# Attention stage: rotary sum moved to GpSimd with a two-slot scratch, and the tensor and scalar engines' work reordered within each unit

A Trainium2 kernel in raw Bass, reviewed for correctness before it was run.

## The reference

~~~python
import numpy as np
import jax
import jax.numpy as jnp
def _softmax(x, axis=-1):
    return jax.nn.softmax(x, axis=axis)
def _gelu(x):
    return jax.nn.gelu(x, approximate=True)
def _silu(x):
    return jax.nn.silu(x)
def _sigmoid(x):
    return jax.nn.sigmoid(x)
def _layernorm(x, axis=-1, eps=1e-05):
    m = jnp.mean(x, axis=axis, keepdims=True)
    v = jnp.var(x, axis=axis, keepdims=True)
    return (x - m) / jnp.sqrt(v + eps)
def _scatter_add(tgt, idx, src, axis=0):
    return tgt.at[idx].add(src)
def _segment_sum(src, seg, n):
    return jax.ops.segment_sum(src, seg, n)
kernel_name = 'mk_hybrid_d1_jaxref_r8_5693bb'
def setup_inputs(seed: int=0):
    np.random.seed(seed)
    _w = jnp.asarray
    def _L0_attn_a_setup():
        import jax, jax.numpy as jnp
        import numpy as np
        NUM_HEADS = 16
        FOCUS_FACTOR = 1.6
        HEAD_REGION = {0: 0, 1: 1, 2: 2}
        def _region_multipliers(seq_len: int, num_heads: int, factor: float) -> jnp.ndarray:
            first_end = max(1, seq_len // 3)
            second_end = max(first_end + 1, 2 * seq_len // 3)
            pos = jnp.arange(seq_len)
            regions = [pos < first_end, (pos >= first_end) & (pos < second_end), pos >= second_end]
            mult = np.ones((num_heads, seq_len), dtype=np.float32)
            mult = jnp.asarray(mult)
            for h, r in HEAD_REGION.items():
                if h < num_heads:
                    mult = mult.at[h].set(1.0 + (factor - 1.0) * regions[r].astype(jnp.float32))
            return mult
        key = jax.random.key(seed)
        k1, k2, k3, k4, k5 = jax.random.split(key, 5)
        B, S, D = (2, 256, 128)
        return {'hidden_states': jax.random.normal(k1, (B, S, D), dtype=jnp.float32), 'c_attn_w': jax.random.normal(k2, (D, 3 * D), dtype=jnp.float32) * 0.02, 'c_attn_b': jax.random.normal(k3, (3 * D,), dtype=jnp.float32) * 0.02, 'c_proj_w': jax.random.normal(k4, (D, D), dtype=jnp.float32) * 0.02, 'c_proj_b': jax.random.normal(k5, (D,), dtype=jnp.float32) * 0.02}
    _L0_attn_a_in = _L0_attn_a_setup()
    def _L0_attn_b_setup():
        import jax, jax.numpy as jnp
        import numpy as np
        HIDDEN = 128
        N_HEADS = 16
        D_HEAD = HIDDEN // N_HEADS
        def _rope(q, k):
            B, H, N, d = q.shape
            inv_freq = 1.0 / 10000.0 ** (jnp.arange(0, d, 2, dtype=jnp.float32) / d)
            pos = jnp.arange(N, dtype=jnp.float32)
            thetas = pos[:, None] * inv_freq[None, :]
            cos, sin = (jnp.cos(thetas), jnp.sin(thetas))
            def rot(x):
                xp = x.reshape(B, H, N, d // 2, 2)
                xx, xy = (xp[..., 0], xp[..., 1])
                rx = xx * cos - xy * sin
                ry = xx * sin + xy * cos
                return jnp.stack([rx, ry], axis=-1).reshape(B, H, N, d)
            return (rot(q), rot(k))
        key = jax.random.key(seed)
        ks = jax.random.split(key, 9)
        B, N, Hd = (4, 256, HIDDEN)
        s = 1.0 / np.sqrt(Hd)
        return {'x': jax.random.normal(ks[0], (B, N, Hd), jnp.float32), 'Wq': jax.random.normal(ks[1], (Hd, Hd), jnp.float32) * s, 'bq': jax.random.normal(ks[2], (Hd,), jnp.float32) * 0.02, 'Wk': jax.random.normal(ks[3], (Hd, Hd), jnp.float32) * s, 'bk': jax.random.normal(ks[4], (Hd,), jnp.float32) * 0.02, 'Wv': jax.random.normal(ks[5], (Hd, Hd), jnp.float32) * s, 'bv': jax.random.normal(ks[6], (Hd,), jnp.float32) * 0.02, 'Wo': jax.random.normal(ks[7], (Hd, Hd), jnp.float32) * s, 'bo': jax.random.normal(ks[8], (Hd,), jnp.float32) * 0.02}
    _L0_attn_b_in = _L0_attn_b_setup()
    def _L0_ffn_setup():
        import jax, jax.numpy as jnp
        import numpy as np
        D_IN, D_HID = (128, 512)
        def _ternary(key, shape):
            return jax.random.randint(key, shape, -1, 2).astype(jnp.float32)
        def _tlin(x, w, s):
            return jnp.einsum('bsi,oi->bso', x, w) * s
        key = jax.random.key(seed)
        ks = jax.random.split(key, 12)
        inv = lambda fan: 1.0 / np.sqrt(fan).astype(np.float32)
        return {'x': jax.random.normal(ks[0], (4, 256, D_IN), dtype=jnp.float32), 'w1_w': _ternary(ks[1], (D_HID, D_IN)), 'w1_s': jax.random.uniform(ks[2], (D_HID,), dtype=jnp.float32) * inv(D_IN), 'w2_w': _ternary(ks[3], (D_HID, D_IN)), 'w2_s': jax.random.uniform(ks[4], (D_HID,), dtype=jnp.float32) * inv(D_IN), 'h1_w': _ternary(ks[5], (D_HID, D_HID)), 'h1_s': jax.random.uniform(ks[6], (D_HID,), dtype=jnp.float32) * inv(D_HID), 'h2_w': _ternary(ks[7], (D_HID, D_HID)), 'h2_s': jax.random.uniform(ks[8], (D_HID,), dtype=jnp.float32) * inv(D_HID), 'w3_w': _ternary(ks[9], (D_IN, D_HID)), 'w3_s': jax.random.uniform(ks[10], (D_IN,), dtype=jnp.float32) * inv(D_HID)}
    _L0_ffn_in = _L0_ffn_setup()
    _d = {'L0_attn_a_hidden_states': _L0_attn_a_in['hidden_states'], 'L0_attn_a_c_attn_w': _L0_attn_a_in['c_attn_w'], 'L0_attn_a_c_attn_b': _L0_attn_a_in['c_attn_b'], 'L0_attn_a_c_proj_w': _L0_attn_a_in['c_proj_w'], 'L0_attn_a_c_proj_b': _L0_attn_a_in['c_proj_b'], 'L0_attn_b_Wq': _L0_attn_b_in['Wq'], 'L0_attn_b_bq': _L0_attn_b_in['bq'], 'L0_attn_b_Wk': _L0_attn_b_in['Wk'], 'L0_attn_b_bk': _L0_attn_b_in['bk'], 'L0_attn_b_Wv': _L0_attn_b_in['Wv'], 'L0_attn_b_bv': _L0_attn_b_in['bv'], 'L0_attn_b_Wo': _L0_attn_b_in['Wo'], 'L0_attn_b_bo': _L0_attn_b_in['bo'], 'L0_ffn_w1_w': _L0_ffn_in['w1_w'], 'L0_ffn_w1_s': _L0_ffn_in['w1_s'], 'L0_ffn_w2_w': _L0_ffn_in['w2_w'], 'L0_ffn_w2_s': _L0_ffn_in['w2_s'], 'L0_ffn_h1_w': _L0_ffn_in['h1_w'], 'L0_ffn_h1_s': _L0_ffn_in['h1_s'], 'L0_ffn_h2_w': _L0_ffn_in['h2_w'], 'L0_ffn_h2_s': _L0_ffn_in['h2_s'], 'L0_ffn_w3_w': _L0_ffn_in['w3_w'], 'L0_ffn_w3_s': _L0_ffn_in['w3_s']}
    _x0 = _d['L0_attn_a_hidden_states']
    _d['L0_attn_a_hidden_states'] = jax.random.normal(jax.random.fold_in(jax.random.key(seed), 1), (16, 512, 128), dtype=_x0.dtype)
    del _x0
    return _d
def reference(L0_attn_a_hidden_states, L0_attn_a_c_attn_w, L0_attn_a_c_attn_b, L0_attn_a_c_proj_w, L0_attn_a_c_proj_b, L0_attn_b_Wq, L0_attn_b_bq, L0_attn_b_Wk, L0_attn_b_bk, L0_attn_b_Wv, L0_attn_b_bv, L0_attn_b_Wo, L0_attn_b_bo, L0_ffn_w1_w, L0_ffn_w1_s, L0_ffn_w2_w, L0_ffn_w2_s, L0_ffn_h1_w, L0_ffn_h1_s, L0_ffn_h2_w, L0_ffn_h2_s, L0_ffn_w3_w, L0_ffn_w3_s):
    def _L0_attn_a_ref(hidden_states, c_attn_w, c_attn_b, c_proj_w, c_proj_b):
        import jax, jax.numpy as jnp
        import numpy as np
        NUM_HEADS = 16
        FOCUS_FACTOR = 1.6
        HEAD_REGION = {0: 0, 1: 1, 2: 2}
        def _region_multipliers(seq_len: int, num_heads: int, factor: float) -> jnp.ndarray:
            first_end = max(1, seq_len // 3)
            second_end = max(first_end + 1, 2 * seq_len // 3)
            pos = jnp.arange(seq_len)
            regions = [pos < first_end, (pos >= first_end) & (pos < second_end), pos >= second_end]
            mult = np.ones((num_heads, seq_len), dtype=np.float32)
            mult = jnp.asarray(mult)
            for h, r in HEAD_REGION.items():
                if h < num_heads:
                    mult = mult.at[h].set(1.0 + (factor - 1.0) * regions[r].astype(jnp.float32))
            return mult
        B, S, D = hidden_states.shape
        H = NUM_HEADS
        hd = D // H
        qkv = hidden_states @ c_attn_w + c_attn_b
        q, k, v = jnp.split(qkv, 3, axis=-1)
        def _reshape(x):
            return x.reshape(B, S, H, hd).transpose(0, 2, 1, 3)
        q, k, v = (_reshape(q), _reshape(k), _reshape(v))
        scores = jnp.einsum('bhqd,bhkd->bhqk', q, k) / jnp.sqrt(jnp.float32(hd))
        causal = jnp.tril(jnp.ones((S, S), dtype=bool))
        mask_value = jnp.finfo(scores.dtype).min
        scores = jnp.where(causal[None, None], scores, mask_value)
        attn = jax.nn.softmax(scores, axis=-1)
        mult = _region_multipliers(S, H, FOCUS_FACTOR)
        scaled = attn * mult[None, :, None, :]
        scaled = scaled / jnp.sum(scaled, axis=-1, keepdims=True)
        div_heads = jnp.zeros((H,), dtype=bool)
        for h in HEAD_REGION:
            if h < H:
                div_heads = div_heads.at[h].set(True)
        attn = jnp.where(div_heads[None, :, None, None], scaled, attn)
        out = jnp.einsum('bhqk,bhkd->bhqd', attn, v)
        out = out.transpose(0, 2, 1, 3).reshape(B, S, D)
        out = out @ c_proj_w + c_proj_b
        return out
    def _L0_attn_b_ref(x, Wq, bq, Wk, bk, Wv, bv, Wo, bo):
        import jax, jax.numpy as jnp
        import numpy as np
        HIDDEN = 128
        N_HEADS = 16
        D_HEAD = HIDDEN // N_HEADS
        def _rope(q, k):
            B, H, N, d = q.shape
            inv_freq = 1.0 / 10000.0 ** (jnp.arange(0, d, 2, dtype=jnp.float32) / d)
            pos = jnp.arange(N, dtype=jnp.float32)
            thetas = pos[:, None] * inv_freq[None, :]
            cos, sin = (jnp.cos(thetas), jnp.sin(thetas))
            def rot(x):
                xp = x.reshape(B, H, N, d // 2, 2)
                xx, xy = (xp[..., 0], xp[..., 1])
                rx = xx * cos - xy * sin
                ry = xx * sin + xy * cos
                return jnp.stack([rx, ry], axis=-1).reshape(B, H, N, d)
            return (rot(q), rot(k))
        B, N, _ = x.shape
        H, d = (N_HEADS, D_HEAD)
        q = (x @ Wq.T + bq).reshape(B, N, H, d).transpose(0, 2, 1, 3)
        k = (x @ Wk.T + bk).reshape(B, N, H, d).transpose(0, 2, 1, 3)
        v = (x @ Wv.T + bv).reshape(B, N, H, d).transpose(0, 2, 1, 3)
        q, k = _rope(q, k)
        scores = jnp.einsum('bhnd,bhmd->bhnm', q, k) / jnp.sqrt(jnp.asarray(d, x.dtype))
        attn = jax.nn.softmax(scores, axis=-1)
        out = jnp.einsum('bhnm,bhmd->bhnd', attn, v)
        out = out.transpose(0, 2, 1, 3).reshape(B, N, H * d)
        return out @ Wo.T + bo
    def _L0_ffn_ref(x, w1_w, w1_s, w2_w, w2_s, h1_w, h1_s, h2_w, h2_s, w3_w, w3_s):
        import jax, jax.numpy as jnp
        import numpy as np
        D_IN, D_HID = (128, 512)
        def _ternary(key, shape):
            return jax.random.randint(key, shape, -1, 2).astype(jnp.float32)
        def _tlin(x, w, s):
            return jnp.einsum('bsi,oi->bso', x, w) * s
        h = jax.nn.silu(_tlin(x, w1_w, w1_s)) * _tlin(x, w2_w, w2_s)
        h = jax.nn.gelu(_tlin(h, h1_w, h1_s), approximate=False)
        h = jax.nn.gelu(_tlin(h, h2_w, h2_s), approximate=False)
        return _tlin(h, w3_w, w3_s)
    x = L0_attn_a_hidden_states
    x = x + _L0_attn_a_ref(_layernorm(x, axis=-1), L0_attn_a_c_attn_w, L0_attn_a_c_attn_b, L0_attn_a_c_proj_w, L0_attn_a_c_proj_b)
    x = x + _L0_ffn_ref(_layernorm(x, axis=-1), L0_ffn_w1_w, L0_ffn_w1_s, L0_ffn_w2_w, L0_ffn_w2_s, L0_ffn_h1_w, L0_ffn_h1_s, L0_ffn_h2_w, L0_ffn_h2_s, L0_ffn_w3_w, L0_ffn_w3_s)
    x = x + _L0_attn_b_ref(_layernorm(x, axis=-1), L0_attn_b_Wq, L0_attn_b_bq, L0_attn_b_Wk, L0_attn_b_bk, L0_attn_b_Wv, L0_attn_b_bv, L0_attn_b_Wo, L0_attn_b_bo)
    x = x + _L0_ffn_ref(_layernorm(x, axis=-1), L0_ffn_w1_w, L0_ffn_w1_s, L0_ffn_w2_w, L0_ffn_w2_s, L0_ffn_h1_w, L0_ffn_h1_s, L0_ffn_h2_w, L0_ffn_h2_s, L0_ffn_w3_w, L0_ffn_w3_s)
    return x
_drawn_inputs = setup_inputs
def setup_inputs(seed=0):
    import zlib
    import numpy as np
    out = dict(_drawn_inputs(seed))
    spreads = {}
    factors = {}
    for name, (base, spread) in spreads.items():
        noise = np.random.default_rng([zlib.crc32(name.encode()), seed]).standard_normal(out[name].shape)
        drawn = base * np.exp(spread * noise) if base else spread * noise
        out[name] = jnp.asarray(drawn.astype(out[name].dtype))
    for name, factor in factors.items():
        out[name] = (out[name] * factor).astype(out[name].dtype)
    return out
~~~

## The kernel before

This version passed the check below.

Parts that the change does not touch are left out, as marked.

~~~python
from contextlib import ExitStack
import concourse.bass as bass
import numpy as np
from concourse import mybir
F32 = mybir.dt.float32
F32R = mybir.dt.float32r
I32 = mybir.dt.int32
BF16 = mybir.dt.bfloat16
ALU = mybir.AluOpType
ACT = mybir.ActivationFunctionType
AX = mybir.AxisListType
P = 128
B = 16
S = 512
D = 128
H = 16
HD = D // H
T = S // P
F = 512
FT = F // P
EPS = 1e-5
FOCUS = 1.6
FOCUS_HEADS = 3
SCALE = float(HD) ** -0.5
PAIRS = H // 2
HALF = PAIRS // 2
GROUPS = H // 4
TERMS = 6
KROWS = TERMS * HD
AUG_AT = 2 * KROWS
AUG = 2
UNITS = GROUPS * T
MAXES = PAIRS * T
MASKED = -1.0e30
W_AT = {"a": 0, "b": F, "h1": 2 * F, "h2": 2 * F + FT * F, "out": 2 * F + 2 * FT * F}
W_COLS = W_AT["out"] + FT * D
W_PIECES = [("prob0", "h1", FT * F), ("prob1", "h2", FT * F), ("o_raw", "a", F), ("o_raw", "b", F), ("o_raw", "out", FT * D)]
def count(per, b, more=0):
    return per * b + more
def wait(eng, sem, value):
    if isinstance(value, int) and value <= 0:
        return
    eng.wait_ge(sem, value)
def wait_apart(eng, s, sem, value):
    if isinstance(value, int):
        wait(eng, sem, value)
        return
    eng.wait_ge(sem, value)
    eng.sem_inc(s["waited"], 1)
def program(nc, a, out):
    ctx = ExitStack()
    with ctx:
        def sb(name, shape, dt=F32):
            return ctx.enter_context(nc.sbuf_tensor(name, shape, dt))
        def sem(name):
            return ctx.enter_context(nc.semaphore(name))
        def dram(name, shape, dt):
            return nc.dram_tensor(name, shape, dt, kind="Internal").ap()
# ... lines 59 to 70 left out
        ps = [ctx.enter_context(nc.psum_tensor(f"ps{i}", [P, 512], F32)) for i in range(2)]
        m["ps_misc"], m["ps_out"] = ps
        m["ps_score"] = ctx.enter_context(nc.psum_tensor("ps_score", [P, 2, 512], F32))
        m["ps_max"] = ctx.enter_context(nc.psum_tensor("ps_max", [P, 4, 512], F32))
# ... lines 75 to 89 left out
        for stage in (lambda sem: attention(nc, sem, m, a, "a", causal=True),
# ... lines 91 to 94 left out
            stage(lambda name: own.append(nc.alloc_semaphore(name=name)) or own[-1])
# ... lines 96 to 150 left out
def norm_stats(dve, m, s, b, first=None):
    wait(dve, s["xhat"], b)
    if first is not None:
        first()
# ... lines 155 to 161 left out
def norm_rstd(pool, m, s, b):
    wait_apart(pool, s, s["mv"], b + 1)
    pool.tensor_scalar(m["var"][:], m["mv"][:, :, 1], EPS, None, ALU.add).then_inc(s["var"], 1)
    pool.wait_ge(s["var"], b + 1)
    wait(pool, s["xhat"], b)
    pool.tensor_tensor(m["rstd"][:], m["var"][:], m["half"][:], ALU.pow).then_inc(s["rstd"], 1)
def norm_apply(dve, m, s, b):
    dve.wait_ge(s["rstd"], b + 1)
    wait(dve, s["xT_ps"], b)
    for t in range(T):
        last = dve.tensor_scalar(m["xhat"][:, t, :], m["x"][:, b, t, :], m["mv"][:, t, 0:1],
                                 m["rstd"][:, t:t + 1], ALU.subtract, ALU.mult)
    last.then_inc(s["xhat"], 1)
def attention(nc, sem, m, a, tag, causal):
    w = a[tag]
    rotary = not causal
    names = ("loads", "w_raw", "w_hi", "w_lo", "w_rest", "focus", "ones", "stats", "mv", "var", "rstd", "xhat", "biased", "xT_ps", "xT", "q_ps", "q_main", "qr_ps",
             "q_turn", "q", "k_ps", "k_main", "kr_ps", "k_turn", "k", "v_ps", "v", "v_aug", "qh", "qr", "qm", "parts", "stored_q", "stored_k",
             "half0", "half1", "max_ps", "max", "nmh", "nm", "nm_ps0", "nm_ps1", "nm_row0", "nm_row1",
             "nm_out", "aug0", "aug1", "score", "prob", "pv", "o_raw", "o_out", "den", "rden", "rden_out",
             "o_in", "r_in", "oT", "proj", "resid")
    s = {n: sem(f"{tag}_{n}") for n in names}
    s["waited"] = m["waited"]
    own = ExitStack()
    def sb(name, shape, dt=F32):
        return own.enter_context(nc.sbuf_tensor(f"{tag}_{name}", shape, dt))
    m["xT"] = sb("xT", [P, S])
    m["weights"] = sb("weights", [P, 6, P])
    m["bias_col"] = sb("bias_col", [P, 4])
    m["bias_row"] = sb("bias_row", [P, 2, D])
    m["rope"] = sb("rope", [P, 4, S])
    m["stack_q"] = [sb(f"stack_q{c}", [P, PAIRS, S], BF16) for c in range(2)]
    m["v_aug"] = [sb(f"v_aug{c}", [P, T, H, HD + 1]) for c in range(2)]
    m["v"] = sb("v", [P, T, D])
    m["qf"] = sb("qf", [P, 2, S])
    m["turned"] = sb("turned", [P, S])
    m["rest"] = sb("rest", [P, S])
    m["parts"] = sb("parts", [P, 2, 3, S], BF16)
    m["prob"] = [sb(f"prob{c}", [P, 4, S]) for c in range(2)]
    m["negmax"] = sb("negmax", [P, T, 2, PAIRS])
    m["nm_parts"] = sb("nm_parts", [P, T, 2, 2, 2, HALF], BF16)
    m["nm_rows"] = sb("nm_rows", [2 * 2 * HALF, 2, S], BF16)
    m["o_raw"] = sb("o_raw", [P, GROUPS, S])
    m["den"] = sb("den", [P, H * S // P])
    m["rden"] = sb("rden", [P, H * S // P])
    m["o_num"] = sb("o_num", [P, S])
    m["o_rden"] = sb("o_rden", [P, S])
    m["oT"] = sb("oT", [P, S])
    W_Q, W_K, W_V, W_QR, W_KR, W_O = range(6)
    def width(j):
        return P * j if causal else 0
    def pipeline(eng, step):
        for n in range(4):
            step(n, n % 2)
        with eng.Fori(2, B // 2) as i:
            step(2 * i, 0)
            step(2 * i + 1, 1)
# ... lines 219 to 222 left out
    misc = [("nm_row1", 2), ("xT", 0)]
    misc += [("q_main", 0), ("q_turn", 0), ("k_main", 0), ("k_turn", 0)] if rotary else [("q", 0), ("k", 0)]
    misc += [("v", 0), ("nm_row0", 1), ("resid", 3)]
    user = {name: i for i, (name, _) in enumerate(misc)}
    def misc_free(pe, n, name):
        index, back = user[name], 0
        while True:
            index -= 1
            if index < 0:
                index, back = index + len(misc), back + 1
                if isinstance(n, int) and n - back < 0:
                    return
            before, lag = misc[index]
# ... lines 236 to 245 left out
    with own, nc.Block() as block:
        @block.sync
        def _(sp):
# ... lines 249 to 265 left out
            def step(n, c):
# ... lines 267 to 288 left out
                if on(n, 0):
                    b = n
                    for i, name in enumerate(("stored_q", "stored_k")):
# ... lines 292 to 294 left out
                        for o in range(2):
                            parts = m["parts"][64 * o:64 * (o + 1), i]
                            rows = m["d_stack"][i, o].rearrange("t d p n -> (d p) t n")
                            if i == 0:
                                for part, lo, hi in ((0, 0, 3), (1, 3, 5), (2, 5, 6)):
                                    sp.dma_start(rows[:, lo:hi],
                                                 parts[:, part:part + 1].broadcast_to([64, hi - lo, S]))\
                                        .then_inc(s[name], 16)
                            else:
                                for lo, hi in ((0, 3), (3, 5), (5, 6)):
                                    sp.dma_start(rows[:, lo:hi], parts[:, 0:hi - lo]).then_inc(s[name], 16)
                    wait_apart(sp, s, s["stored_q"], count(96, b, 96))
                    wait_apart(sp, s, s["stored_k"], count(96, b, 96))
                for h in range(2):
                    if on(n, 0):
                        b = n
                        wait_apart(sp, s, s["score"], count(4 * UNITS, b - 2, 2 * UNITS * (h + 1)))
                        pairs = slice(HALF * h, HALF * (h + 1))
                        for o in range(2):
                            q, k = (m["d_stack"][i, o].rearrange("t d p n -> (t d) p n") for i in range(2))
                            rows = slice(KROWS * o, KROWS * (o + 1))
                            sp.dma_start(m["stack_q"][c][rows, pairs, :], q[:, pairs, :])\
                                .then_inc(s[f"half{h}"], 16)
                            sp.dma_start(m["stack_k"][c][rows, o, pairs, :], k[:, pairs, :])\
                                .then_inc(s[f"half{h}"], 16)
                    if h == 0 and on(n, 1):
                        aug(n, 0, n - 1, 1 - c)
            if causal:
                for i, (place, name, cols) in enumerate(W_PIECES):
                    sp.dma_start(raw(i), a["w_" + name].rearrange("(k p) f -> p k f", p=P))\
                        .then_inc(s["w_raw"], 16)
            pipeline(sp, step)
        @block.gpsimd
        def _(pool):
            for c in range(2):
                last = pool.memset(m["v_aug"][c][:], 1.0)
            last.then_inc(s["ones"], 1)
            pool.wait_ge(s["loads"], 80 if rotary else 64)
            def step(n, c):
                if on(n, 2):
                    negated_max_parts(n - 2, 1)
                if on(n, 0):
                    b = n
                    norm_rstd(pool, m, s, b)
                    pool.wait_ge(s["xhat"], b + 1)
                    bias = m["bias_row"][:, 1:2, :].broadcast_to([P, T, D])
                    pool.tensor_tensor(m["x"][:, b], m["x"][:, b], bias, ALU.add).then_inc(s["biased"], 1)
                    for i, name in enumerate(("q", "k")):
                        pool.wait_ge(s[name], b + 1)
                        wait_apart(pool, s, s["stored_q" if i == 0 else "stored_k"], count(96, b))
                        full, part = m["qf"][:, i], m["parts"][:, i]
                        pool.tensor_copy(part[:, 0], full).then_inc(s["qh"], 1)
                        pool.wait_ge(s["qh"], count(2, b, i + 1))
                        pool.tensor_tensor(m["rest"][:], full, part[:, 0], ALU.subtract).then_inc(s["qr"], 1)
                        wait_apart(pool, s, s["qr"], count(2, b, i + 1))
                        pool.tensor_copy(part[:, 1], m["rest"][:]).then_inc(s["qm"], 1)
                        pool.wait_ge(s["qm"], count(2, b, i + 1))
                        pool.tensor_tensor(part[:, 2], m["rest"][:], part[:, 1], ALU.subtract).then_inc(s["parts"], 1)
                if on(n, 1):
                    negated_max_parts(n - 1, 0)
                if on(n, 3):
                    b = n - 3
                    pool.wait_ge(s["o_in"], count(16, b, 16))
                    pool.wait_ge(s["r_in"], count(16 * HD, b, 16 * HD))
                    wait(pool, s["proj"], b)
                    pool.tensor_tensor(m["oT"][:], m["o_num"][:], m["o_rden"][:], ALU.mult).then_inc(s["oT"], 1)
                if on(n, 0):
                    b = n
                    pool.wait_ge(s["v"], b + 1)
                    wait_apart(pool, s, s["pv"], count(UNITS, b - 1))
                    to, v = m["v_aug"][c], m["v"][:].rearrange("p t (h d) -> p t h d", h=H)
                    lo = FOCUS_HEADS if causal else 0
                    if causal:
                        pool.tensor_tensor(to[:, :, 0:lo, 0:HD], v[:, :, 0:lo],
                                           to[:, :, 0:lo, HD:HD + 1].broadcast_to([P, T, lo, HD]), ALU.mult)
                    pool.tensor_copy(to[:, :, lo:H, 0:HD], v[:, :, lo:H]).then_inc(s["v_aug"], 1)
            def negated_max_parts(b, h):
                pool.wait_ge(s["max"], count(MAXES, b, MAXES // 2 * (h + 1)))
                wait_apart(pool, s, s[f"nm_ps{h}"], b)
                full = m["negmax"][:, :, :, HALF * h:HALF * (h + 1)]
# ... lines 375 to 389 left out
        def _(dve):
            dve.wait_ge(s["loads"], 80 if rotary else 64)
            def split_weights():
                dve.wait_ge(s["w_raw"], 16 * len(W_PIECES))
                for i, (_, name, cols) in enumerate(W_PIECES):
                    at = slice(W_AT[name], W_AT[name] + cols)
                    full = raw(i).rearrange("p k f -> p (k f)")
                    dve.tensor_copy(m["w_hi"][:, at], full).then_inc(s["w_hi"], 1)
                    dve.wait_ge(s["w_hi"], i + 1)
                    dve.tensor_tensor(m["w_lo"][:, at], full, m["w_hi"][:, at].bitcast(F32), ALU.subtract)\
                        .then_inc(s["w_lo"], 1)
                    dve.wait_ge(s["w_lo"], i + 1)
                    dve.tensor_reduce(m["w_rest"][:, i:i + 1], m["w_lo"][:, at].bitcast(F32), AX.X, ALU.max,
                                      apply_absolute_value=True).then_inc(s["w_rest"], 1)
            def project(b, name, i):
                if not rotary:
                    dve.wait_ge(s[f"{name}_ps"], b + 1)
                    wait(dve, s["parts"], count(2, b, i - 1))
                    dve.tensor_scalar(m["qf"][:, i], m["ps_misc"][:], m["bias_col"][:, i:i + 1],
                                      1.0 if i else SCALE, ALU.add, ALU.mult).then_inc(s[name], 1)
                    return
                dve.wait_ge(s[f"{name}_ps"], b + 1)
                wait(dve, s["parts"], count(2, b, i - 1))
                dve.scalar_tensor_tensor(out=m["qf"][:, i], in0=m["ps_misc"][:], scalar=m["bias_col"][:, i:i + 1],
                                         in1=m["rope"][:, 2 * i], op0=ALU.add, op1=ALU.mult)\
                    .then_inc(s[f"{name}_main"], 1)
            def turn(b, name, i):
                dve.wait_ge(s[f"{name}r_ps"], b + 1)
                dve.scalar_tensor_tensor(out=m["turned"][:], in0=m["ps_misc"][:],
                                         scalar=m["bias_col"][:, 2 + i:3 + i], in1=m["rope"][:, 2 * i + 1],
                                         op0=ALU.add, op1=ALU.mult).then_inc(s[f"{name}_turn"], 1)
                dve.wait_ge(s[f"{name}_turn"], b + 1)
                dve.wait_ge(s[f"{name}_main"], b + 1)
                dve.tensor_tensor(m["qf"][:, i], m["qf"][:, i], m["turned"][:], ALU.add).then_inc(s[name], 1)
            def max_of(b, k):
                p, t = k // T, k % T
                if k % (MAXES // 2) == 0:
                    wait(dve, s["nm"], count(2, b - 1, 1 + k // (MAXES // 2)))
                dve.wait_ge(s["max_ps"], count(MAXES, b, k + 1))
                keys = P * (t + 1) if causal else S
                dve.tensor_reduce(m["negmax"][:, t, :, p], m["ps_max"][:, 2 * (k % 2):2 * (k % 2) + 2, 0:keys],
                                  AX.X, ALU.max, negate=True).then_inc(s["max"], 1)
            def step(n, c):
                for u in range(UNITS):
                    if on(n, 0):
                        if u == 0:
                            norm_stats(dve, m, s, n)
                        if u == 1:
                            norm_apply(dve, m, s, n)
                        if u == SLOT["q"] + 1:
                            project(n, "q", 0)
                        if u == SLOT["k"] + 1:
                            project(n, "k", 1)
                        if rotary and u == SLOT["qr"] + 1:
                            turn(n, "q", 0)
                        if rotary and u == SLOT["kr"] + 1:
                            turn(n, "k", 1)
                        if u == SLOT["v"] + 1:
                            dve.wait_ge(s["v_ps"], n + 1)
                            wait(dve, s["v_aug"], n)
                            dve.tensor_tensor(m["v"][:], m["ps_misc"][:].rearrange("p (t d) -> p t d", t=T),
                                              m["bias_row"][:, 0:1, :].broadcast_to([P, T, D]), ALU.add)\
                                .then_inc(s["v"], 1)
                    if on(n, 3):
                        b = n - 3
                        if u == 5:
                            dve.wait_ge(s["den"], count(16, b, 16))
                            wait(dve, s["rden_out"], count(16, b))
                            dve.reciprocal(m["rden"][:], m["den"][:]).then_inc(s["rden"], 1)
                        if u == SLOT["proj"] + 1:
                            dve.wait_ge(s["proj"], b + 1)
                            dve.wait_ge(s["biased"], b + 1)
                            dve.tensor_tensor(m["x"][:, b], m["ps_misc"][:].rearrange("p (t d) -> p t d", t=T),
                                              m["x"][:, b], ALU.add).then_inc(s["resid"], 1)
                    if on(n, 1):
                        max_of(n - 1, 2 * u)
                        max_of(n - 1, 2 * u + 1)
                if causal and isinstance(n, int) and n == 0:
                    split_weights()
            pipeline(dve, step)
        @block.scalar
        def _(act):
            def nm_row(b, h):
                act.wait_ge(s[f"nm_ps{h}"], b + 1)
                wait(act, s["nm_out"], count(32, b - 1, 16 * (h + 1)))
                act.activation(m["nm_rows"][:, h, :], m["ps_misc"][0:16, 0:S // 2].bitcast(BF16), ACT.Copy)\
                    .then_inc(s[f"nm_row{h}"], 1)
            def group_out(b, G):
                act.wait_ge(s["pv"], count(UNITS, b, T * (G + 1)))
                wait(act, s["o_out"], count(128, b))
                act.activation(m["o_raw"][:, G], m["ps_out"][:], ACT.Copy).then_inc(s["o_raw"], 1)
            def step(n, c):
                if causal and isinstance(n, int) and n == 2:
                    act.wait_ge(s["w_rest"], len(W_PIECES))
                for u in range(UNITS):
                    if u == SLOT["nm1"] + 1 and on(n, 2):
                        nm_row(n - 2, 1)
                    if u == SLOT["nm0"] + 1 and on(n, 1):
                        nm_row(n - 1, 0)
                    if u == SLOT["xT"] + 1 and on(n, 0):
                        act.wait_ge(s["xT_ps"], n + 1)
                        wait(act, s["v_ps"], n)
                        act.activation(m["xT"][:], m["ps_misc"][:], ACT.Copy).then_inc(s["xT"], 1)
                    for g in range(4):
                        if g == 2 and u == 1 and on(n, 3):
                            group_out(n - 3, GROUPS - 1)
                        if not on(n, 2):
                            continue
                        b = n - 2
                        if g == 2 and u % T == 1 and u > T:
                            group_out(b, u // T - 1)
                        if g == 0:
                            wait(act, s["pv"], count(UNITS, b, u - 1))
                        act.wait_ge(s["score"], count(4 * UNITS, b, 4 * u + g + 1))
                        lo = width(u % T)
                        act.activation(m["prob"][u % 2][:, g, lo:S], m["ps_score"][:, g % 2, 0:S - lo], ACT.Exp)\
                            .then_inc(s["prob"], 1)
            pipeline(act, step)
        @block.tensor
        def _(pe):
            pe.wait_ge(s["loads"], 80 if rotary else 64)
            def score(b, c, u, g):
                G, j = u // T, u % T
                p, o = 2 * G + g // 2, g % 2
                if g == 0 and u % (UNITS // 2) == 0:
                    h = u // (UNITS // 2)
                    pe.wait_ge(s[f"half{h}"], count(64, b, 64))
                    pe.wait_ge(s[f"aug{h}"], count(32, b, 32))
                wait(pe, s["prob"], count(4 * UNITS, b, 4 * u + g - 1))
                lo, rows = width(j), slice(0, AUG_AT + 2 * AUG)
                last = pe.matmul(m["ps_score"][:, g % 2, 0:S - lo], m["stack_k"][c][rows, o, p, P * j:P * (j + 1)],
                                 m["stack_q"][c][rows, p, lo:S], start=True, stop=True)
                if causal:
                    last = pe.matmul(m["ps_score"][:, g % 2, 0:P], m["mask_k"][:], m["ident_b"][:],
                                     start=False, stop=True, skip_group_check=True)
                last.then_inc(s["score"], 1)
            def maxes(b, c, k):
                p, t = k // T, k % T
                if k % (MAXES // 2) == 0:
                    pe.wait_ge(s[f"half{k // (MAXES // 2)}"], count(64, b, 64))
                wait(pe, s["max"], count(MAXES, b, k - 1))
                keys = P * (t + 1) if causal else S
                for o in range(2):
                    rows = slice(0, AUG_AT)
                    to = m["ps_max"][:, 2 * (k % 2) + o]
                    last = pe.matmul(to[:, 0:keys], m["stack_q"][c][rows, p, P * t:P * (t + 1)],
                                     m["stack_k"][c][rows, o, p, 0:keys], start=True, stop=True)
                if causal:
                    for o in range(2):
                        last = pe.matmul(m["ps_max"][:, 2 * (k % 2) + o, keys - P:keys], m["mask_q"][:],
                                         m["ident_b"][:], start=False, stop=True, skip_group_check=True)
                last.then_inc(s["max_ps"], 1)
            def weigh(b, c, u):
                G, j = u // T, u % T
                if u == 0:
                    pe.wait_ge(s["v_aug"], b + 1)
                if j == 0:
                    wait(pe, s["o_raw"], count(GROUPS, b, G))
                pe.wait_ge(s["prob"], count(4 * UNITS, b, 4 * u + 4))
                lo = width(j)
                for g in range(4):
                    last = pe.matmul(m["ps_out"][32 * g:32 * g + HD + 1, lo:S], m["v_aug"][c][:, j, 4 * G + g, :],
                                     m["prob"][u % 2][:, g, lo:S], start=(j == 0), stop=(j == T - 1),
                                     skip_group_check=True)
                last.then_inc(s["pv"], 1)
            def turn_maxima(n, b, h):
                pe.wait_ge(s["nm"], count(2, b, h + 1))
                misc_free(pe, n, f"nm_row{h}")
                for t in range(T):
                    last = pe.transpose(m["ps_misc"][0:16, P // 2 * t:P // 2 * (t + 1)].bitcast(BF16),
                                        m["nm_parts"][:, t, h].rearrange("p a b c -> p (a b c)"), m["ident_b"][:])
                last.then_inc(s[f"nm_ps{h}"], 1)
            def linear(n, name, which, done):
                misc_free(pe, n, name)
                pe.wait_ge(s["xT"], n + 1)
                pe.matmul(m["ps_misc"][:], m["weights"][:, which], m["xT"][:], start=True, stop=True)\
                    .then_inc(s[done], 1)
            def misc_work(n, u):
                if u == SLOT["nm1"] and on(n, 2):
                    turn_maxima(n, n - 2, 1)
                if u == SLOT["nm0"] and on(n, 1):
                    turn_maxima(n, n - 1, 0)
                if u == SLOT["proj"] and on(n, 3):
                    pe.wait_ge(s["oT"], n - 3 + 1)
                    misc_free(pe, n, "resid")
                    for t in range(T):
                        last = pe.matmul(m["ps_misc"][:, P * t:P * (t + 1)], m["oT"][:, P * t:P * (t + 1)],
                                         m["weights"][:, W_O], start=True, stop=True)
                    last.then_inc(s["proj"], 1)
                if not on(n, 0):
                    return
                if u == SLOT["xT"]:
                    pe.wait_ge(s["xhat"], n + 1)
                    misc_free(pe, n, "xT")
                    for t in range(T):
                        last = pe.transpose(m["ps_misc"][:, P * t:P * (t + 1)], m["xhat"][:, t, :], m["ident"][:])
                    last.then_inc(s["xT_ps"], 1)
                if u == SLOT["q"]:
                    linear(n, "q_main" if rotary else "q", W_Q, "q_ps")
                if u == SLOT["k"]:
                    linear(n, "k_main" if rotary else "k", W_K, "k_ps")
                if rotary and u == SLOT["qr"]:
                    linear(n, "q_turn", W_QR, "qr_ps")
                if rotary and u == SLOT["kr"]:
                    linear(n, "k_turn", W_KR, "kr_ps")
                if u == SLOT["v"]:
                    misc_free(pe, n, "v")
                    for t in range(T):
                        last = pe.matmul(m["ps_misc"][:, P * t:P * (t + 1)], m["xT"][:, P * t:P * (t + 1)],
                                         m["weights"][:, W_V], start=True, stop=True)
                    last.then_inc(s["v_ps"], 1)
            def step(n, c):
                for u in range(UNITS):
                    if on(n, 2):
                        score(n - 2, c, u, 0)
                    if on(n, 1):
                        maxes(n - 1, 1 - c, 2 * u)
                    if on(n, 2):
                        score(n - 2, c, u, 1)
                    if u == 0 and on(n, 3):
                        weigh(n - 3, 1 - c, UNITS - 1)
                    if u > 0 and on(n, 2):
                        weigh(n - 2, c, u - 1)
                    if on(n, 2):
                        score(n - 2, c, u, 2)
                    if on(n, 1):
                        maxes(n - 1, 1 - c, 2 * u + 1)
                    if on(n, 2):
                        score(n - 2, c, u, 3)
                    misc_work(n, u)
            pipeline(pe, step)
SLOT = {"nm1": 1, "xT": 2, "q": 3, "qr": 4, "k": 5, "kr": 6, "v": 7, "nm0": 9, "proj": 13}
def ffn(nc, sem, m, a, tag, out):
    names = ("halved", "flag", "stats", "mv", "var", "rstd", "xhat", "xT_ps", "xT_hi", "xT", "a_ps", "b_ps",
             "tanh", "ut", "h1f", "h1_hi", "h1", "l2_ps", "h2f", "h2_hi", "h2", "l3_ps", "h3f", "h3_hi", "h3",
             "y_ps", "y", "resid", "stored")
    s = {n: sem(f"{tag}_{n}") for n in names}
    s["waited"] = m["waited"]
    with ExitStack() as own:
        def sb(name, shape, dt=F32):
            return own.enter_context(nc.sbuf_tensor(f"{tag}_{name}", shape, dt))
        xT = sb("xT", [P, 2, S], F32R)
        tanh, ut, h1f = (sb(name, [P, 2, S]) for name in ("tanh", "ut", "h1f"))
        hf = {2: sb("h2f", [P, 2, S]), 3: sb("h3f", [P, 2, S])}
        h = {k: sb(f"h{k}", [P, 2, FT, S], F32R) for k in (1, 2, 3)}
        y = sb("y", [P, T, D])
        s_half, s_gate = sb("s_half", [P, FT]), sb("s_gate", [P, FT])
        flags, flag_f, flag = sb("flags", [P, 1]), sb("flag_f", [1, 1]), sb("flag", [1, 1], I32)
        w_hi, w_lo = m["w_hi"], m["w_lo"]
        def pipeline(eng, step):
# ... lines 640 to 647 left out
        with nc.Block() as block:
# ... lines 649 to 675 left out
            def _(dve):
# ... lines 677 to 679 left out
                dve.tensor_tensor(s_gate[:], s_half[:], m["s_col"][:, 1], ALU.mult)
                dve.tensor_reduce(flags[:], m["w_rest"][:], AX.X, ALU.max).then_inc(s["halved"], 1)
                dve.wait_ge(s["flag"], 1)
                dve.tensor_reduce(flag_f[:], m["ps_misc"][0:1, 0:P], AX.X, ALU.max).then_inc(s["halved"], 1)
                dve.wait_ge(s["halved"], 3)
                dve.tensor_scalar(flag[:], flag_f[:], 0.0, None, ALU.is_gt).then_inc(s["halved"], 1)
                norm_stats(dve, m, s, 0)
                norm_apply(dve, m, s, 0)
                def gated(n, f):
# ... lines 689 to 698 left out
                    if f == 0:
                        wait(dve, s["l2_ps"], count(FT, n))
                    dve.tensor_copy(h[1][:, 0, f], h1f[:, f % 2]).then_inc(s["h1_hi"], 1)
                    dve.wait_ge(s["h1_hi"], count(FT, n, f + 1))
                    dve.tensor_tensor(h[1][:, 1, f], h1f[:, f % 2], h[1][:, 0, f], ALU.subtract)\
                        .then_inc(s["h1"], 1)
                def step(n):
                    if on(n, 0):
                        dve.wait_ge(s["xT_hi"], n + 1)
                        dve.tensor_tensor(xT[:, 1], m["ps_misc"][:], xT[:, 0], ALU.subtract).then_inc(s["xT"], 1)
                    if on(n, 2):
                        b = n - 2
                        wait(dve, s["resid"], b)
                        dve.wait_ge(s["y_ps"], b + 1)
                        dve.tensor_tensor(y[:], m["ps_out"][:].rearrange("p (t d) -> p t d", t=T),
                                          m["s3_row"][:].rearrange("p (o d) -> p o d", o=1)
                                          .broadcast_to([P, T, D]), ALU.mult).then_inc(s["y"], 1)
                        dve.wait_ge(s["y"], b + 1)
                        dve.tensor_tensor(m["x"][:, b], y[:], m["x"][:, b], ALU.add).then_inc(s["resid"], 1)
                    if on(n, -1):
                        norm_stats(dve, m, s, n + 1)
# ... lines 720 to 729 left out
            def _(act):
                act.wait_ge(s["halved"], 2)
                def gelu(b, k, reader):
                    for f in range(FT):
                        act.wait_ge(s[f"l{k}_ps"], count(FT, b, f + 1))
                        wait(act, s[f"h{k}"], count(FT, b, f - 1))
                        act.activation(hf[k][:, f % 2], m["ps_hid"][:, f % 2], ACT.Gelu,
                                       scale=m["s_col"][:, k, f:f + 1]).then_inc(s[f"h{k}f"], 1)
                        act.wait_ge(s[f"h{k}f"], count(FT, b, f + 1))
                        if f == 0:
                            wait(act, s[reader], b if reader == "y_ps" else count(FT, b))
                        act.activation(h[k][:, 0, f], hf[k][:, f % 2], ACT.Copy).then_inc(s[f"h{k}_hi"], 1)
                def gate(n, f):
                    act.wait_ge(s["a_ps"], count(FT, n, f + 1))
                    wait(act, s["ut"], count(FT, n, f - 1))
                    act.activation(tanh[:, f % 2], m["ps_a"][:, f % 2], ACT.Tanh, scale=s_half[:, f:f + 1])\
                        .then_inc(s["tanh"], 1)
                def step(n):
                    if on(n, 0):
                        act.wait_ge(s["xT_ps"], n + 1)
                        wait(act, s["b_ps"], count(FT, n))
                        act.activation(xT[:, 0], m["ps_misc"][:], ACT.Copy).then_inc(s["xT_hi"], 1)
                    if on(n, 1):
                        gelu(n - 1, 2, "l3_ps")
# ... lines 754 to 763 left out
            def _(pe):
                pe.wait_ge(m["ffn_loaded"], m["ffn_loads"])
                pe.wait_ge(s["halved"], 2)
                pe.transpose(m["ps_misc"][0:1, 0:P], flags[:], m["ident"][:]).then_inc(s["flag"], 1)
                pe.wait_ge(s["halved"], 4)
                has_low = pe.value_load(flag[:], min_val=0, max_val=1)
                def program_of(whole):
                    weights = (w_hi, w_lo) if whole else (w_hi,)
                    def product(to, cols, moving, first, last):
                        pairs = [(w, part) for w in weights for part in range(2)]
                        for i, (w, part) in enumerate(pairs):
# ... lines 775 to 787 left out
                    def gates(n, f):
                        for name, done, reader in (("a", "a_ps", "ut"), ("b", "b_ps", "h1f")):
                            wait(pe, s[reader], count(FT, n, f - 1))
                            at = W_AT[name] + P * f
                            product(m[f"ps_{name}"][:, f % 2], slice(at, at + P), lambda part: xT[:, part],
                                    True, True).then_inc(s[done], 1)
                    def step(n):
                        b = n - 1
                        if on(n, 0):
                            pe.wait_ge(s["xhat"], n + 1)
                            wait(pe, s["xT"], n)
                            for t in range(T):
                                mm = pe.transpose(m["ps_misc"][:, P * t:P * (t + 1)], m["xhat"][:, t, :],
                                                  m["ident"][:])
                            mm.then_inc(s["xT_ps"], 1)
                        if on(n, 2):
                            wait(pe, s["y"], n - 2)
                            for i in range(FT):
                                pe.wait_ge(s["h3"], count(FT, n - 2, i + 1))
# ... lines 807 to 816 left out
                        if on(n, 1):
                            layer(b, 2, lambda f: wait(pe, s["h3f"], count(FT, b, f - 2)) if f < 2
                                  else pe.wait_ge(s["h2f"], count(FT, b, f - 1)))
                        if on(n, 0):
# ... lines 821 to 875 left out
def kernel(**inputs):
# ... lines 877 to 880 left out
    a = {k[3:]: nc.dram_tensor(k, v.shape, mybir.dt.from_np(v.dtype), kind="ExternalInput").ap()
# ... lines 882 to 885 left out
    out = nc.dram_tensor("out", (B, S, D), F32, kind="ExternalOutput").ap()
# ... lines 887 to 890 left out
~~~

## The change

In the rotary attention, the vector engine now writes only the two products of the rotation, and GpSimd adds them just before it splits q and k into bf16 parts. `turned` gets one slot for q and one for k so that the engines can run apart. The row-maximum matmuls are issued one bank at a time and spread between the score matmuls. The weighting matmuls come after the third score, and ScalarE drains `ps_out` at the start of a unit, so each engine has work queued while another catches up.

~~~diff
--- before.py
+++ after.py
@@ -193,9 +193,9 @@
     m["stack_q"] = [sb(f"stack_q{c}", [P, PAIRS, S], BF16) for c in range(2)]
     m["v_aug"] = [sb(f"v_aug{c}", [P, T, H, HD + 1]) for c in range(2)]
     m["v"] = sb("v", [P, T, D])
     m["qf"] = sb("qf", [P, 2, S])
-    m["turned"] = sb("turned", [P, S])
+    m["turned"] = sb("turned", [P, 2, S])
     m["rest"] = sb("rest", [P, S])
     m["parts"] = sb("parts", [P, 2, 3, S], BF16)
     m["prob"] = [sb(f"prob{c}", [P, 4, S]) for c in range(2)]
     m["negmax"] = sb("negmax", [P, T, 2, PAIRS])
@@ -339,8 +339,13 @@
                     pool.wait_ge(s["xhat"], b + 1)
                     bias = m["bias_row"][:, 1:2, :].broadcast_to([P, T, D])
                     pool.tensor_tensor(m["x"][:, b], m["x"][:, b], bias, ALU.add).then_inc(s["biased"], 1)
                     for i, name in enumerate(("q", "k")):
+                        if rotary:
+                            pool.wait_ge(s[f"{name}_turn"], b + 1)
+                            pool.wait_ge(s[f"{name}_main"], b + 1)
+                            pool.tensor_tensor(m["qf"][:, i], m["qf"][:, i], m["turned"][:, i], ALU.add)\
+                                .then_inc(s[name], 1)
                         pool.wait_ge(s[name], b + 1)
                         wait_apart(pool, s, s["stored_q" if i == 0 else "stored_k"], count(96, b))
                         full, part = m["qf"][:, i], m["parts"][:, i]
                         pool.tensor_copy(part[:, 0], full).then_inc(s["qh"], 1)
@@ -414,14 +419,12 @@
                                          in1=m["rope"][:, 2 * i], op0=ALU.add, op1=ALU.mult)\
                     .then_inc(s[f"{name}_main"], 1)
             def turn(b, name, i):
                 dve.wait_ge(s[f"{name}r_ps"], b + 1)
-                dve.scalar_tensor_tensor(out=m["turned"][:], in0=m["ps_misc"][:],
+                wait(dve, s[name], b)
+                dve.scalar_tensor_tensor(out=m["turned"][:, i], in0=m["ps_misc"][:],
                                          scalar=m["bias_col"][:, 2 + i:3 + i], in1=m["rope"][:, 2 * i + 1],
                                          op0=ALU.add, op1=ALU.mult).then_inc(s[f"{name}_turn"], 1)
-                dve.wait_ge(s[f"{name}_turn"], b + 1)
-                dve.wait_ge(s[f"{name}_main"], b + 1)
-                dve.tensor_tensor(m["qf"][:, i], m["qf"][:, i], m["turned"][:], ALU.add).then_inc(s[name], 1)
             def max_of(b, k):
                 p, t = k // T, k % T
                 if k % (MAXES // 2) == 0:
                     wait(dve, s["nm"], count(2, b - 1, 1 + k // (MAXES // 2)))
@@ -490,14 +493,14 @@
                         act.wait_ge(s["xT_ps"], n + 1)
                         wait(act, s["v_ps"], n)
                         act.activation(m["xT"][:], m["ps_misc"][:], ACT.Copy).then_inc(s["xT"], 1)
                     for g in range(4):
-                        if g == 2 and u == 1 and on(n, 3):
+                        if g == 0 and u == 1 and on(n, 3):
                             group_out(n - 3, GROUPS - 1)
                         if not on(n, 2):
                             continue
                         b = n - 2
-                        if g == 2 and u % T == 1 and u > T:
+                        if g == 0 and u % T == 1 and u > T:
                             group_out(b, u // T - 1)
                         if g == 0:
                             wait(act, s["pv"], count(UNITS, b, u - 1))
                         act.wait_ge(s["score"], count(4 * UNITS, b, 4 * u + g + 1))
@@ -522,24 +525,23 @@
                 if causal:
                     last = pe.matmul(m["ps_score"][:, g % 2, 0:P], m["mask_k"][:], m["ident_b"][:],
                                      start=False, stop=True, skip_group_check=True)
                 last.then_inc(s["score"], 1)
-            def maxes(b, c, k):
+            def maxes(b, c, k, o):
                 p, t = k // T, k % T
-                if k % (MAXES // 2) == 0:
+                if k % (MAXES // 2) == 0 and o == 0:
                     pe.wait_ge(s[f"half{k // (MAXES // 2)}"], count(64, b, 64))
-                wait(pe, s["max"], count(MAXES, b, k - 1))
+                if o == 0:
+                    wait(pe, s["max"], count(MAXES, b, k - 1))
                 keys = P * (t + 1) if causal else S
-                for o in range(2):
-                    rows = slice(0, AUG_AT)
-                    to = m["ps_max"][:, 2 * (k % 2) + o]
-                    last = pe.matmul(to[:, 0:keys], m["stack_q"][c][rows, p, P * t:P * (t + 1)],
-                                     m["stack_k"][c][rows, o, p, 0:keys], start=True, stop=True)
+                to = m["ps_max"][:, 2 * (k % 2) + o]
+                last = pe.matmul(to[:, 0:keys], m["stack_q"][c][0:AUG_AT, p, P * t:P * (t + 1)],
+                                 m["stack_k"][c][0:AUG_AT, o, p, 0:keys], start=True, stop=True)
                 if causal:
-                    for o in range(2):
-                        last = pe.matmul(m["ps_max"][:, 2 * (k % 2) + o, keys - P:keys], m["mask_q"][:],
-                                         m["ident_b"][:], start=False, stop=True, skip_group_check=True)
-                last.then_inc(s["max_ps"], 1)
+                    last = pe.matmul(to[:, keys - P:keys], m["mask_q"][:], m["ident_b"][:],
+                                     start=False, stop=True, skip_group_check=True)
+                if o == 1:
+                    last.then_inc(s["max_ps"], 1)
             def weigh(b, c, u):
                 G, j = u // T, u % T
                 if u == 0:
                     pe.wait_ge(s["v_aug"], b + 1)
@@ -602,21 +604,22 @@
                 for u in range(UNITS):
                     if on(n, 2):
                         score(n - 2, c, u, 0)
                     if on(n, 1):
-                        maxes(n - 1, 1 - c, 2 * u)
+                        maxes(n - 1, 1 - c, 2 * u, 0)
+                        maxes(n - 1, 1 - c, 2 * u, 1)
+                        maxes(n - 1, 1 - c, 2 * u + 1, 0)
                     if on(n, 2):
                         score(n - 2, c, u, 1)
+                        score(n - 2, c, u, 2)
                     if u == 0 and on(n, 3):
                         weigh(n - 3, 1 - c, UNITS - 1)
                     if u > 0 and on(n, 2):
                         weigh(n - 2, c, u - 1)
                     if on(n, 2):
-                        score(n - 2, c, u, 2)
+                        score(n - 2, c, u, 3)
                     if on(n, 1):
-                        maxes(n - 1, 1 - c, 2 * u + 1)
-                    if on(n, 2):
-                        score(n - 2, c, u, 3)
+                        maxes(n - 1, 1 - c, 2 * u + 1, 1)
                     misc_work(n, u)
             pipeline(pe, step)
 SLOT = {"nm1": 1, "xT": 2, "q": 3, "qr": 4, "k": 5, "kr": 6, "v": 7, "nm0": 9, "proj": 13}
 def ffn(nc, sem, m, a, tag, out):
~~~

## The check

The check is the build for the chip, then a run in the instruction-level simulator with its race detector on. The run must end, and the outputs must be finite and agree with the reference within bounds. The ways it can end:

A. it passes
B. a data race: two accesses to the same memory (SBUF, PSUM or DRAM) that nothing orders, a PSUM bank conflict among them
C. a semaphore race: a wait that different increments can meet, or an increment or clear that is not ordered with a wait and can change what the wait sees
D. deadlock or hang: instructions wait on each other for ever, whether the build finds the cycle, the simulator stops, or the run times out
E. NaN or inf turns up in an output or on the way
F. wrong values: finite, but they differ from the reference by more than the check allows
G. a read of memory that was never written or still holds another tile's data, or an access out of bounds
H. the build refuses the kernel: no space, an operand or instruction that the hardware rules do not allow, or a check of the builder such as low-precision accumulation
I. the chip stops the program with an error

## The review, before the run

**`turned` and `qf`.** The vector engine writes `turned[:, i]` and increments `q_turn` or `k_turn`. GpSimd waits for that and for `q_main`/`k_main` before adding.
- Reuse of `turned`: `wait(dve, s[name], b)` asks for b earlier GpSimd sums, which is exactly every reader of that slot.
- Reuse of `qf`: `project` waits for `parts` at 2b-1 (q) or 2b (k). The chain add → `q` → `qh` → `qr` → `qm` → `parts` is waited on at each link.
- The sum and the following copy are both on GpSimd. The retained `pool.wait_ge(s[name], b + 1)` orders them.
- `s["q"]` and `s["k"]` still have one incrementing engine per stage: GpSimd in the rotary stage, the vector engine in the causal one.
- `ps_misc` is released by `q_turn`/`k_turn` as before.
- On GpSimd, existing code uses `wait_apart` before copies and scalar ops, and plain waits before `tensor_tensor`. The new sum is a `tensor_tensor`, so its plain waits fit.

**`ps_max`.** The pair for k uses banks 2(k%2) and 2(k%2)+1. The o=0 call waits for `max` at 32b+k-1, so maximum k-2 has been read. The o=1 call follows on the same in-order engine. `max_ps` fires only from o=1, after its mask matmul. The mask follows its own `start=True` matmul in its own bank; the calls interleaved with it use other banks. The `half` wait is kept on k=0 and k=16, both even and both reached with o=0 first.

**`ps_score`.** Score (u,2) waits for 64b+4u+1 probs, so prob (u,0) has left bank 0. Score (u,3) likewise waits for prob (u,1).

**`ps_out`.** At u=5, ScalarE's `group_out` needs `pv` = 16b+4, that is weigh 0 to 3. Weigh 3 was issued at PE unit 4. Weigh 4, issued at unit 5, waits for `o_raw` = 4b+1. ScalarE supplies that before prob (5,0), which score (5,2) already needs. At u=1 the previous batch's last weigh was issued at unit 0. No cycle.

**Least trusted place: the new PE order as a deadlock risk.** PE now stops at maxes (2u+1, 0) before score (u,1) and before weigh.
- It needs `max` = 32b+2u, the vector engine's last maximum of unit u-1. That unit needs PE misc work only up to u-2 and maxima up to 2u-1, both already issued.
- At unit 0 the end of GpSimd's previous trip waits for `pv`, which PE's weigh of the older batch supplies. That weigh sits behind maxes (1,0), which needs only the previous trip's maxima, and score (0,2), which needs only prob (0,0). ScalarE has no `group_out` at u=0.
- At unit 2 the wait reaches `norm_apply`, hence `rstd`. GpSimd can supply that once the unit 0 weigh is done.
- At unit 6 the wait reaches the reciprocal and `den`. Those need `o_raw` from u=1 and the sync queue, and nothing from PE's unit 6.
- At unit 5 `group_out` waits for the older batch's `o_out`, which depends on ScalarE's u=1 copy.
- `turn` for batch b needs the sum of batch b-1, made in the preceding GpSimd trip.

**Prologue and tail.** Zero and negative constants skip the wait. Weigh and `group_out` keep their `on` guards.

**Space.** `turned` grows by 2 KiB per partition. The attention buffers add up to about 85.5 KiB. The stage-wide ones that can be inferred (`x` 32, `w_hi` and `w_lo` 44, `stack_k` 32, small ones about 4) give roughly 198 KiB. The skill's SBUF page leaves about 208 KiB usable. The allocation lines are partly hidden, so a small doubt remains.

**Numerics.** The same fp32 sum runs on another engine; matmul operands and accumulation are unchanged.

Chances: A 90%, B 3%, C 1%, D 3%, E 0.3%, F 0.7%, G 0.5%, H 1.3%, I 0.2%.

Forecast: A

## The result

The version passed the check.

## Which parts matter

Each of these was run through the same check:

- the change without its part at lines 343 to 343 (from `pool.wait_ge(s[name], b + 1)`) of the kernel before: deadlocked ("DeadlockException: Deadlock detected! / simulate(): machine quiescent with 41 timeline(s) still parked — deadlock: /   core 0 I-10073: parked on SemWait { wait: SyncWait { sync_type: semaphore, id: 124, ant_name: Some("b_q"), wait_mode: sem_ge_imm, wait_value: Some(1), wait_reg: None }, receive_overhead_ns: 35 }")
- the change without its part at lines 418 to 494 (from `dve.scalar_tensor_tensor(out=m["turned"][:], in0=m["ps_misc"][:],`) of the kernel before: was refused by the build ("AssertionError: scalar_tensor_tensor free size mismatch: AP[0] has 1024 elements per partition, AP[1] has 512 elements per partition /   line 474, in _: pipeline(dve, step) /   line 215, in pipeline: step(n, n % 2)")

## Why

The version passed, with the race detector on. What follows is read from the code unless a run is named.

**The rotary sum changes hands.** For the rotation the vector engine now increments only `q_main`/`k_main` and `q_turn`/`k_turn`. GpSimd waits for both, adds, and gives `.then_inc(s[name], 1)`.

The run without the GpSimd block decides this part. There, nothing in the rotary stage increments `q`, and the tool reports a wait on `Some("b_q")` for `Some(1)`. In code order GpSimd's first trip reaches `pool.wait_ge(s[name], b + 1)` with b = 0 and i = 0. The other wait on `q` for 1 in the lines shown is in `turn` at b = 1, in the vector engine's next trip, behind `max_of(0, 0)`. That maximum needs stacks built from GpSimd's `parts`, so the vector engine should not get so far. The tool text does not name the engine. The wait has no holder, because the increment does not exist.

**Two slots in `turned`.** The vector engine writes the q product at u = 5 and the k product at u = 7. Nothing in between waits for GpSimd's q sum of the same batch. With one slot, the k product could overwrite a q product still unread, which would be a race (not run).

The run that kept the old vector-engine lines (and, in the same range, ScalarE's old `if g == 2 and u == 1` line) was refused with "AP[0] has 1024 elements per partition, AP[1] has 512". That shows only that the `[P, 2, S]` tile and the `[:, i]` index belong together.

**Reuse in the next batch.** `wait(dve, s[name], b)` protects the slot. An earlier wait on the same engine already implies it: `project` waits for `parts` at 2b-1 for q and 2b for k, and each such count follows the sum of batch b-1. Writing `b + 1` in the new wait would hang (not run): the vector engine would wait for a sum that waits for its own `q_turn`.

**`ps_max`.** `maxes(..., 0)` waits for `max` at 32b+k-1, so maximum k-2 has been read from that pair of banks. The o = 1 call follows on the same in-order engine, and only it increments `max_ps`. An increment on both calls would count two per maximum and let the vector engine read early (not run). Each mask matmul follows its own `start=True` matmul in the same bank.

**PE order.** `maxes(2u+1, 0)` now stands before score (u,1) and waits for 32b+2u. That is the vector engine's last maximum of unit u-1, whose matmuls were issued before. The vector engine's unit u-1 needs PE's side work only up to unit u-2.

**`group_out`.** `weigh(u-1)` now follows score (u,2), which needs prob (u,0). At u = 5 ScalarE first waits for `pv` = 16b+4. Weigh 3 supplies it, and PE issued that in unit 4. Had the drain moved to g = 0 of u = 4, ScalarE would wait for weigh 3 before prob (4,0), while PE would hold weigh 3 behind score (4,2), which waits for that prob. The `u % T == 1` test avoids this cycle (not run).

**Not settled.** No run leaves out the PE reorder alone, the `group_out` move alone or the new `turn` wait alone. Whether each is needed, and what each gains in time, is not shown.

## On a chip

Speed is open: the Trainium skill's GPSIMD Engine Reference measures a two-input add on GpSimd at about twice the vector engine's time and says that the two share SBUF interfaces, so the gain from moving the sum is not shown. Nothing shown runs this version on a chip, so its results there rest on the semaphore orderings read from the code.

## The review in hindsight

The forecast was right. The deciding step was to treat the PE reorder as the main deadlock risk and to follow the wait at `maxes (2u+1, 0)` back to the vector engine's unit u-1, then through units 0, 2, 5 and 6.

One statement is incomplete and one is looser than the code. On `turned` the review says of `wait(dve, s[name], b)` that it "asks for b earlier GpSimd sums, which is exactly every reader of that slot". That is true, but it does not notice that the `parts` wait in `project`, earlier on the same engine, already orders the reuse.

It also says that existing GpSimd code uses "plain waits before `tensor_tensor`". In the causal stage, `wait_apart(pool, s, s["pv"], count(UNITS, b - 1))` stands directly before a `tensor_tensor`. The rule was therefore not exact, although the new sum does match several existing `tensor_tensor` calls with plain waits.

The review did not explain why `turned` needed a second slot, which is the change that keeps the k product off the unread q product. The doubt about space was fair with the allocation lines partly hidden, and the build settled it.

## What to carry to other kernels

When an operation moves to another engine, check that its semaphore increment moves with it and that every old waiter still has a source; the run without the new GpSimd sum parked on `b_q` for want of one increment. When a buffer gains a slot, change the shape and every index together; the run that mixed them was refused over 1024 against 512 elements.
